# Moving the transposes of the rounded gated activations, for all but the last token tile, from the tensor engine to DMA transposes of a bf16 copy

A Trainium2 kernel in raw Bass, reviewed for correctness before it was run.

## The reference

~~~python
import numpy as np
import jax
import jax.numpy as jnp
def _softmax(x, axis=-1):
    return jax.nn.softmax(x, axis=axis)
def _gelu(x):
    return jax.nn.gelu(x, approximate=True)
def _silu(x):
    return jax.nn.silu(x)
def _sigmoid(x):
    return jax.nn.sigmoid(x)
def _layernorm(x, axis=-1, eps=1e-05):
    m = jnp.mean(x, axis=axis, keepdims=True)
    v = jnp.var(x, axis=axis, keepdims=True)
    return (x - m) / jnp.sqrt(v + eps)
def _scatter_add(tgt, idx, src, axis=0):
    return tgt.at[idx].add(src)
def _segment_sum(src, seg, n):
    return jax.ops.segment_sum(src, seg, n)
kernel_name = 'mk_xattn_ffn_d1_seqx_r8_2c07eb'
def setup_inputs(seed: int=0):
    np.random.seed(seed)
    _w = jnp.asarray
    def _rec_inputs():
        import jax
        import jax.numpy as jnp
        _rk = jax.random.key(seed)
        x = 7.22e-05 + 1 * jax.random.normal(jax.random.fold_in(_rk, 1), (16, 56, 256), jnp.float32)
        _lenS = 56 - jax.random.randint(jax.random.fold_in(_rk, 7), (16,), 0, max(1, 56 // 4) + 1, jnp.int32)
        _lenS2 = 1500 - jax.random.randint(jax.random.fold_in(_rk, 8), (16,), 0, max(1, 1500 // 4) + 1, jnp.int32)
        _ctx_512P = jax.random.normal(jax.random.fold_in(_rk, 11), (16, 16, 64), jnp.float32)
        _ctx_512c = jax.random.dirichlet(jax.random.fold_in(_rk, 511), 0.3 * jnp.ones((16,), jnp.float32), (16, 1500))
        _ctx_512t = jnp.einsum('bsk,bkd->bsd', _ctx_512c, _ctx_512P)
        _ctx_512t = _ctx_512t * jax.lax.rsqrt(jnp.mean(jnp.square(_ctx_512t)) + 1e-12) * 0.953939
        ctx_512 = -0.000514642 + 1.00011 * (_ctx_512t + 0.3 * jax.random.normal(jax.random.fold_in(_rk, 611), (16, 1500, 64), jnp.float32))
        return (x, ctx_512)
    x, ctx_512 = _rec_inputs()
    def _L0_xattn_setup():
        import jax, jax.numpy as jnp
        import numpy as np
        B, S, H, NH, L = (2, 256, 256, 16, 64)
        HD = H // NH
        key = jax.random.key(seed)
        k1, k2, k3, k4, k5 = jax.random.split(key, 5)
        scale = 0.02
        return {'q': jax.random.normal(k1, (B, S, H), dtype=jnp.float32), 'latent_kv': jax.random.normal(k2, (B, S, L), dtype=jnp.float32), 'Wq': jax.random.normal(k3, (H, H), dtype=jnp.float32) * scale, 'Wkv_expand': jax.random.normal(k4, (2 * H, L), dtype=jnp.float32) * scale, 'Wout': jax.random.normal(k5, (H, H), dtype=jnp.float32) * scale}
    _L0_xattn_all = _L0_xattn_setup()
    _L0_xattn_in = {k: v for k, v in _L0_xattn_all.items() if k in ('Wq', 'Wkv_expand', 'Wout')}
    del _L0_xattn_all
    def _L0_ffn_setup():
        import jax, jax.numpy as jnp
        import numpy as np
        EPS = 1e-05
        def _quant_weight(w):
            scale = jnp.mean(jnp.abs(w)) + EPS
            wq = jnp.clip(jnp.round(w / scale), -1.0, 1.0)
            return (wq, scale)
        def _quant_act(x):
            s = jnp.max(jnp.abs(x), axis=-1, keepdims=True) / 127.0 + EPS
            xq = jnp.clip(jnp.round(x / s), -128.0, 127.0)
            return (xq, s)
        def _qlinear(x, w):
            wq, ws = _quant_weight(w)
            xq, xs = _quant_act(x)
            y = jnp.einsum('bsi,oi->bso', xq, wq)
            return y * xs * ws
        key = jax.random.key(seed)
        k1, k2, k3, k4 = jax.random.split(key, 4)
        H, I = (256, 1024)
        x = jax.random.normal(k1, (4, 512, H), dtype=jnp.float32)
        w_gate = jax.random.normal(k2, (I, H), dtype=jnp.float32) * (1.0 / np.sqrt(H))
        w_up = jax.random.normal(k3, (I, H), dtype=jnp.float32) * (1.0 / np.sqrt(H))
        w_down = jax.random.normal(k4, (H, I), dtype=jnp.float32) * (1.0 / np.sqrt(I))
        return {'x': x, 'w_gate': w_gate, 'w_up': w_up, 'w_down': w_down}
    _L0_ffn_all = _L0_ffn_setup()
    _L0_ffn_in = {k: v for k, v in _L0_ffn_all.items() if k in ('w_gate', 'w_up', 'w_down')}
    del _L0_ffn_all
    return {'x': x, 'ctx_512': ctx_512, 'L0_xattn_Wq': _L0_xattn_in['Wq'], 'L0_xattn_Wkv_expand': _L0_xattn_in['Wkv_expand'], 'L0_xattn_Wout': _L0_xattn_in['Wout'], 'L0_ffn_w_gate': _L0_ffn_in['w_gate'], 'L0_ffn_w_up': _L0_ffn_in['w_up'], 'L0_ffn_w_down': _L0_ffn_in['w_down']}
def reference(x, ctx_512, L0_xattn_Wq, L0_xattn_Wkv_expand, L0_xattn_Wout, L0_ffn_w_gate, L0_ffn_w_up, L0_ffn_w_down):
    import jax
    import jax.numpy as jnp
    def _L0_xattn_ref(q, latent_kv, Wq, Wkv_expand, Wout):
        import jax, jax.numpy as jnp
        import numpy as np
        B, S, H, NH, L = (2, 256, 256, 16, 64)
        HD = H // NH
        b, sq, _ = q.shape
        sk = latent_kv.shape[1]
        qp = q @ Wq.T
        kv = latent_kv @ Wkv_expand.T
        k, v = jnp.split(kv, 2, axis=-1)
        qh = qp.reshape(b, sq, NH, HD).transpose(0, 2, 1, 3)
        kh = k.reshape(b, sk, NH, HD).transpose(0, 2, 1, 3)
        vh = v.reshape(b, sk, NH, HD).transpose(0, 2, 1, 3)
        inv_sqrt_d = 1.0 / jnp.sqrt(jnp.float32(HD))
        scores = jnp.einsum('bhqd,bhkd->bhqk', qh, kh) * inv_sqrt_d
        causal = jnp.tril(jnp.ones((sq, sk), dtype=bool))
        scores = jnp.where(causal, scores, jnp.finfo(scores.dtype).min)
        attn = jax.nn.softmax(scores, axis=-1)
        out = jnp.einsum('bhqk,bhkd->bhqd', attn, vh)
        out = out.transpose(0, 2, 1, 3).reshape(b, sq, H)
        return out @ Wout.T
    def _L0_ffn_ref(x, w_gate, w_up, w_down):
        import jax, jax.numpy as jnp
        import numpy as np
        EPS = 1e-05
        def _quant_weight(w):
            scale = jnp.mean(jnp.abs(w)) + EPS
            wq = jnp.clip(jnp.round(w / scale), -1.0, 1.0)
            return (wq, scale)
        def _quant_act(x):
            s = jnp.max(jnp.abs(x), axis=-1, keepdims=True) / 127.0 + EPS
            xq = jnp.clip(jnp.round(x / s), -128.0, 127.0)
            return (xq, s)
        def _qlinear(x, w):
            wq, ws = _quant_weight(w)
            xq, xs = _quant_act(x)
            y = jnp.einsum('bsi,oi->bso', xq, wq)
            return y * xs * ws
        gate = jax.nn.silu(_qlinear(x, w_gate))
        up = _qlinear(x, w_up)
        return _qlinear(gate * up, w_down)
    x = x + _L0_xattn_ref(_layernorm(x, axis=-1), ctx_512, L0_xattn_Wq, L0_xattn_Wkv_expand, L0_xattn_Wout)
    x = x + _L0_ffn_ref(_layernorm(x, axis=-1), L0_ffn_w_gate, L0_ffn_w_up, L0_ffn_w_down)
    return x
_drawn_inputs = setup_inputs
def setup_inputs(seed=0):
    import zlib
    import numpy as np
    out = dict(_drawn_inputs(seed))
    spreads = {}
    factors = {'L0_xattn_Wq': 62.609}
    for name, (base, spread) in spreads.items():
        noise = np.random.default_rng([zlib.crc32(name.encode()), seed]).standard_normal(out[name].shape)
        drawn = base * np.exp(spread * noise) if base else spread * noise
        out[name] = jnp.asarray(drawn.astype(out[name].dtype))
    for name, factor in factors.items():
        out[name] = (out[name] * factor).astype(out[name].dtype)
    return out
~~~

## The kernel before

This version passed the check below.

Parts that the change does not touch are left out, as marked.

~~~python
from contextlib import ExitStack
from concourse import mybir
F32, BF16, F16 = mybir.dt.float32, mybir.dt.bfloat16, mybir.dt.float16
ALU = mybir.AluOpType
ACT = mybir.ActivationFunctionType
AX_X = mybir.AxisListType.X
P = 128
EPS = 1e-5
NEG = -3.0e38
MAGIC = 1.5 * 2.0 ** 23
CODED = MAGIC + 0x4600
NT_SLOT0 = 8
GU0 = NT_SLOT0
HT0 = GU0 + 2
DN0 = HT0 + 1
OP_SLOTS = [3, 4, 5, 6, 7, 9, 10]
AMAX_SLOTS = [4, 5, 6, 7, 8, 10, 11]
XQ_SLOTS = [6, 6, 8, 10, 11, 12, 13]
LN1_SLOTS = {-1: [1, 2, 3, 4, 5], 0: [], 1: [6], 2: [], 3: []}
ABS_SLOTS = {(0, 'scalar'): [0], (1, 'scalar'): [1], (3, 'scalar'): [2]}
MEAN_SLOTS = [1, 4, 4]
ROUND_SLOTS = [1, 2, 4, 4, 4, 6]
SIGN_SLOTS = [3, 4, 5, 5, 5, 7]
WARM_PRODUCTS = 6
WARM_MORE = {}
X_PARTS = [(0, 1), (1, 3), (3, 7)]
SYNC_LOADS = ['x0', 'ctx0', 'ctx1', 'hold0', 'x1', 'x2', 'hold1', 'f0', 'wo0', 'f1', 'f2']
ACT_LOADS = ['wkv0', 'ctx2', 'ctx3', 'wq0', 'tables']
K_FIRST, K_REST, K_ALL = (0, 1), (1, 4), (0, 4)
MISC_JOBS = {-1: [('wkvT', 0), ('ctxT', 0), ('wqT', 0), ('k', 0, (0, 1), (0, 1)), ('ctxT', 1), ('xT', 0), ('wkvT', 1), ('q', 0, 1),
# ... lines 31 to 37 left out
VECTOR_READS = [('k', 0, (0, 1), (0, 1)), ('v', 2), ('k', 0, (1, 4), (0,)), ('xT', 4), ('xT', 2), ('woT', 0), ('xT', 0)]
SUM_TILES = [5, 6]
AT_BEHIND = [3, 5, 8]
SUB_BEHIND = {0: 1, 1: 3, 2: 13, 3: 3}
WIDE = [('k', 0, K_FIRST, (0, 1)), ('k', 0, K_REST, (0,)), ('k', 0, K_REST, (1,))]
KEY_GROUPS = [[], [(0, 2), (2, 4)]]
WIDENINGS = {0: [], 1: [(1, 0, 1)], 2: [(1, 1, 0), (1, 1, 1)], 3: [(1, 0, 0)], 4: [], 5: []}
ROUNDER = [('gpsimd', 'gpsimd'), ('gpsimd', 'gpsimd'), ('gpsimd', 'gpsimd'), ('gpsimd', 'gpsimd'), ('gpsimd', 'gpsimd'),
 ('vector', 'gpsimd'), ('vector', 'vector')]
FINISHER = ['gpsimd', 'gpsimd', 'gpsimd', 'gpsimd', 'vector', 'gpsimd', 'vector']
def xattn_ffn(nc, x, ctx_512, wq, wkv, wout, w_gate, w_up, w_down, out):
    B, S, C = x.shape
    L = ctx_512.shape[2]
    I = w_gate.shape[0]
    HD = 16
    R = 3
    NB = 4
    NH = C // HD
    T = B * S
    NT = T // P
    HALVES = C // P
    NP = B // 2
    PJ = NP // 2
    Q = 64
    RH = 2
    NG4 = 4
    HV = HD + 1
    CT = RH * S
    KT = PJ * 2 * S
    VB = 4
    NC8 = I // P
    GC = 512
    NG = I // GC
    HC = GC // P
    WN = I * C
    WF = WN // P
    PIECE = 1024
    NPIECE = WF // PIECE
    SCALE = float(HD) ** -0.5
    assert T % P == 0 and S <= Q and HALVES == 2 and NG == 2 and KT <= 512 and NT == 7 and L == Q and NP == GU0
    SLOTS = DN0 + NT
    OP_AT = {s: t for t, s in enumerate(OP_SLOTS)}
    AMAX_AT = {s: t for t, s in enumerate(AMAX_SLOTS)}
    for slots in (OP_SLOTS, AMAX_SLOTS, MEAN_SLOTS, ROUND_SLOTS, SIGN_SLOTS):
        assert slots == sorted(slots)
    assert len(OP_AT) == len(AMAX_AT) == NT
    DV = 1
    assert [t for s in sorted(LN1_SLOTS) for t in LN1_SLOTS[s]] == list(range(DV, NT)) and max(LN1_SLOTS) <= OP_SLOTS[0]
    K_JOBS = [job for s in sorted(MISC_JOBS) for job in MISC_JOBS[s] if job[0] == "k"]
    Q_JOBS = [job for s in sorted(MISC_JOBS) for job in MISC_JOBS[s] if job[0] == "q"]
    misc = {s: list(MISC_JOBS.get(s, [])) for s in range(-1, SLOTS)}
    for w in range(3):
        misc[MEAN_SLOTS[w]] += [("mean", w)]
    for t in range(NT):
        misc[XQ_SLOTS[t]] += [("xqT", t)]
    def ht_halves(t):
        return [("ht", t, 0), ("ht", t, 1)] if t == NT - 1 else [("ht", t, None)]
    misc_no = {job: n for n, job in enumerate(misc[-1])}
    for s in range(SLOTS):
        at_jobs = [("aT", s - 2)] if 0 <= s - 2 < NP - 1 else []
        tr_jobs = [("tr", s - 1, 0), ("tr", s - 1, 1)] if 0 <= s - 1 < NP else []
        op_jobs = [("op", OP_AT[s])] if s in OP_AT else []
        pv_jobs = [("pv", s - 1)] if 0 <= s - 1 < NP else []
        ht_jobs = ht_halves(s - HT0) if 0 <= s - HT0 < NT else []
        dn_jobs = [("dn", s - DN0)] if 0 <= s - DN0 < NT else []
        at_last = [("aT", NP - 1)] if s == NP else []
        first_jobs = tr_jobs + at_jobs if s in AT_BEHIND else at_jobs + tr_jobs
        last_jobs = dn_jobs + ht_jobs if s == HT0 + NT - 1 else ht_jobs + dn_jobs
        for job in first_jobs + misc[s] + op_jobs + pv_jobs + at_last + last_jobs:
            misc_no[job] = len(misc_no)
    def reader(job):
        return "vector" if job in VECTOR_READS else "scalar"
    with ExitStack() as ctx:
        def sb(name, shape, dt=F32):
            return ctx.enter_context(nc.sbuf_tensor(name, shape, dt))
        def sem(name):
            return ctx.enter_context(nc.semaphore(name))
# ... lines 115 to 136 left out
        ident = sb("ident", [P, P])
        ident_h = sb("ident_h", [P, P], F16)
        sel = sb("sel", [P, Q], BF16)
        causal = sb("causal", [P, S], BF16)
# ... lines 141 to 154 left out
        amax = sb("amax", [P, 2, NT])
        s_tok = sb("s_tok", [P, 2, NT])
        r_tok = sb("r_tok", [P, 2, NT])
        s_out = sb("s_out", [P, 3, NT])
        asum = sb("asum", [P, 3])
        w_scale = sb("w_scale", [P, 3])
        w_inv = sb("w_inv", [P, 3])
        tern = sb("tern", [P, 3, WF], BF16)
        warm = tern[:, 0, 0:512]
        wT = sb("wT", [P, 2, NC8, HALVES, P], BF16)
        wdT = sb("wdT", [P, HALVES, NC8, P], BF16)
        h_sb = sb("h_sb", [P, 3, I])
        hT = sb("hT", [P, 2, NC8, P], BF16)
        o_sb = k_wide[:, 0, :, :, :].rearrange("p f h k -> p (f h k)").rearrange("p (t c) -> p t c", t=NT)
        g_sb = wf_sb[:, 0, :].rearrange("p (n i) -> p n i", n=2)
        h_int = wf_sb[:, 1, :].rearrange("p (n c i) -> p n c i", n=2, c=NG)
        SC = ctx.enter_context(nc.psum_tensor("sc", [P, 4, 512], F32))
        MI = [ctx.enter_context(nc.psum_tensor(f"bank{i}", [P, 512], F32)) for i in range(NB)]
        x_in = [sem(f"x_in{i}") for i in range(len(X_PARTS))]
        ctx_in = sem("ctx_in")
        wkv_in, wq_in, wo_in = sem("wkv_in"), sem("wq_in"), sem("wo_in")
        wf_in = [sem(f"wf_in{i}") for i in range(3)]
        wt_in = [sem(f"wt_in{i}") for i in range(3)]
        out_done = sem("out_done")
        const_ready = sem("const_ready")
# ... lines 180 to 186 left out
        veps_first, rstd_first, xn_first = sem("veps_first"), sem("rstd_first"), sem("xn_first")
        kw_ready = [[sem(f"kw_ready{c}{g}") for g in range(len(KEY_GROUPS[c]))] for c in range(2)]
        misc_written = sem("misc_written")
        misc_read = [sem(f"misc_read{i}") for i in range(NB)]
        scores_written, sub_ready = sem("scores_written"), sem("sub_ready")
        rden_ready = sem("rden_ready")
        veps_ready, negm_ready, rstd_ready = sem("veps_ready"), sem("negm_ready"), sem("rstd_ready")
        y_ready = sem("y_ready")
        yint_ready = sem("yint_ready")
        asum_ready = [sem(f"asum_ready{w}") for w in range(3)]
        w_inv_ready = sem("w_inv_ready")
        w_int_ready, tern_ready = sem("w_int_ready"), sem("tern_ready")
        gu_written, silu_ready, h_ready = sem("gu_written"), sem("silu_ready"), sem("h_ready")
        gu_scale_ready = sem("gu_scale_ready")
        table_in_ready = sem("table_in_ready")
        warm_ready = sem("warm_ready")
        o_ready = sem("o_ready")
        r_ready = sem("r_ready")
        hint_ready = {(e, c): sem(f"hint_{e}{c}") for e in ("gpsimd", "vector", "scalar") for c in range(NG)}
        def rounded(t, c):
            e = ROUNDER[t][c]
            return hint_ready[e, c], sum(ROUNDER[i][c] == e for i in range(t + 1))
        def wait_read(eng, *jobs):
            for bank in range(NB):
                counts = [misc_no[j] // NB + 1 for j in jobs if misc_no[j] % NB == bank]
                if counts:
                    eng.wait_ge(misc_read[bank], max(counts))
        def misc_read_at(job):
            return misc_read[misc_no[job] % NB], misc_no[job] // NB + 1
        def finished(t):
            if FINISHER[t] == "vector":
                return misc_read_at(("dn", t))
            return o_ready, FINISHER[:t + 1].count("gpsimd")
        CONSTS = ["ident", "minus_half", "head_mask", "sel", "causal", "ident_h"]
        def const(eng, name):
            eng.wait_ge(const_ready, CONSTS.index(name) + 1)
        def x_part(t):
            return next(i for i, (a, b) in enumerate(X_PARTS) if a <= t < b)
        def widen(eng, ops, c, hf, g):
            j0, j1 = KEY_GROUPS[c][g]
            cols = slice(2 * S * j0, 2 * S * j1)
            n = 2 * S * (j1 - j0)
            const(eng, "head_mask")
            wait_read(eng, *[job for job in K_JOBS if job[1] == c and job[2][0] <= j0 < job[2][1] and hf in job[3]])
            ops.tensor_tensor(k_wide[:, c, hf, :, cols], kT[:, c, hf, None, cols].to_broadcast([P, RH, n]),
                              head_mask[:, 0:RH, None].to_broadcast([P, RH, n]),
                              ALU.mult).then_inc(kw_ready[c][g], 1)
        x_v = x.rearrange("b s c -> (b s) c").rearrange("(t p) c -> p t c", p=P)
        out_v = out.rearrange("b s c -> (b s) c").rearrange("(t p) c -> p t c", p=P)
        def round_h(eng, ops, engine, t, c):
            if ROUNDER[t][c] != engine:
                return
            eng.wait_ge(r_ready, t + 1)
            if t >= 2:
                eng.wait_ge(misc_written, misc_no[("ht", t - 2, None)] + 1)
            ops.tensor_scalar(h_int[:, t % 2, c, :], h_sb[:, t % 3, GC * c:GC * c + GC], r_tok[:, 1, t:t + 1], CODED,
                              ALU.mult, ALU.add).then_inc(hint_ready[engine, c], 1)
        block = ctx.enter_context(nc.Block())
        def load(eng, name):
            kind, i = (name[:-1], int(name[-1])) if name[-1].isdigit() else (name, 0)
            if kind == "hold":
                eng.wait_ge((wkv_in, x_in[1])[i], 16)
                return
            if kind == "x":
                a, b = X_PARTS[i]
                eng.dma_start(x_sb[:, a:b, :], x_v[:, a:b, :]).then_inc(x_in[i], 16)
            elif kind == "ctx":
                eng.dma_start(ctx_sb[S // 2 * i:S // 2 * i + S // 2, :, :],
                              ctx_512[i::4, 0:S, :].rearrange("b (k e) l -> k b (e l)", e=2)).then_inc(ctx_in, 16)
            elif kind == "wkv":
                eng.dma_start(wkv_sb[:, :, :], wkv.rearrange("(p o) c -> p o c", o=4)).then_inc(wkv_in, 16)
            elif kind == "wq":
                eng.dma_start(wq_sb[:, :, :], wq.rearrange("(o p) c -> p o c", p=P)).then_inc(wq_in, 16)
            elif kind == "wo":
                eng.dma_start(wo_sb[:, :, :], wout.rearrange("(o p) c -> p o c", p=P)).then_inc(wo_in, 16)
            else:
                w = (w_gate, w_up, w_down)[i]
                eng.dma_start(wf_sb[:, i, :].rearrange("p (a c) -> p a c", c=w.shape[1]),
                              w.rearrange("(a p) c -> p a c", p=P)).then_inc(wf_in[i], 16)
        def read_misc(eng, copy, job):
            n = misc_no[job]
            kind, i = job[0], job[1]
            bank = MI[n % NB]
            eng.wait_ge(misc_written, n + 1)
            if kind == "wkvT":
                last = copy(wkvT[:, C * i:C * i + C], bank[:, 0:C])
            elif kind == "ctxT":
                last = copy(ctxT[:, KT // 2 * i:KT // 2 * i + KT // 2].rearrange("l (k e) -> l e k", e=2),
# ... lines 275 to 295 left out
            elif kind in ("wqT", "woT"):
                last = copy((wqT if kind == "wqT" else woT)[:, :, :],
                            bank[:, :].rearrange("p (i o) -> p i o", i=HALVES))
            elif kind == "xT":
                last = copy(xnT[:, :, P * i:P * i + P], bank[:, 0:C].rearrange("p (i o) -> p i o", i=HALVES))
            elif kind == "q":
                p0, p1 = job[1:]
                last = copy(qT[:, :, 2 * p0:2 * p1, 0:S],
                            bank[:, 0:HALVES * 2 * S * (p1 - p0)].rearrange("p (i b q) -> p i b q", i=HALVES, q=S), scale=SCALE)
            elif kind == "v":
                eng.wait_ge(pads_ready, 1)
                for par in range(2):
                    last = copy(v_wide[:, VB * i:VB * i + VB, :, HV * par:HV * par + HD],
                                bank[:, :].rearrange("p (b h d) -> p b h d", b=VB, d=HD),
                                scale=parity_mask[:, par:par + 1])
            elif kind == "mean":
                last = copy(w_scale[:, i:i + 1], bank[:, 0:1], bias=EPS)
            elif kind == "tr":
                if i >= 2:
                    eng.wait_ge(misc_written, misc_no[("pv", i - 2)] + 1)
                n0 = 4 * 2 * S * job[2]
                last = nc.scalar.activation(pT[:, i % 2, n0:n0 + 4 * 2 * S].rearrange("p (m b q) -> p m b q", m=4, b=2),
                                            bank[:, :].rearrange("p (m b q) -> p m b q", m=4, b=2)[:, :, :, 0:S], ACT.Exp)
            elif kind == "aT":
                last = copy(attnT[:, :, 2 * S * i:2 * S * i + 2 * S].rearrange("p i (b q) -> p i b q", b=2),
                            bank[:, 0:C].rearrange("p (i b q) -> p i b q", i=HALVES, b=2)[:, :, :, 0:S])
            elif kind == "xqT":
                codes = bank[:, :].bitcast(F16)[:, 0:C].rearrange("p (i o) -> p i o", i=HALVES)
                last = copy(xqT[:, i, :, :], codes, scale=256.0, bias=-1536.0)
            elif kind == "ht":
                if i >= 2:
                    eng.wait_ge(misc_written, misc_no[("dn", i - 2)] + 1)
                c0, c1 = (0, NC8) if job[2] is None else (HC * job[2], HC * job[2] + HC)
                codes = bank[:, :].bitcast(F16)[:, 0:P * (c1 - c0)]
                last = copy(hT[:, i % 2, c0:c1, :], codes.rearrange("p (c q) -> p c q", q=P), scale=256.0, bias=-1536.0)
            last.then_inc(misc_read[n % NB], 1)
        @block.sync
        def _(sp):
            for name in SYNC_LOADS:
                load(sp, name)
            for w in range(3):
                dst = wT[:, w, :, :, :].rearrange("p a k o -> p (a k) o") if w < 2 else \
                    wdT[:, :, :, :].rearrange("p k c o -> p (k c) o")
                sp.wait_ge(tern_ready, NPIECE * (w + 1))
                sp.dma_start_transpose(dst, tern[:, w, :]).then_inc(wt_in[w], 16)
            for t in range(NT):
                sp.wait_ge(*finished(t))
                sp.dma_start(out_v[:, t, :], o_sb[:, t, :]).then_inc(out_done, 16)
            sp.wait_ge(out_done, 16 * NT)
        @block.gpsimd
        def _(pool):
            def done(ins):
                ins.then_inc(const_ready, 1)
            def diagonal(ap, base, cols):
                return nc.gpsimd.affine_select(out=ap, in_=ap, compare_op=ALU.not_equal, fill=1.0, base=base,
                                               pattern=[[-1, cols]], channel_multiplier=1)
            own = sem("pool_chain")
            n = [0]
            def link(ins):
                n[0] += 1
                ins.then_inc(own, 1)
# ... lines 357 to 391 left out
            def first_layer_norm(s):
                for t in LN1_SLOTS.get(s, []):
                    moments_to_factors(t)
                    power(t)
                    if t >= 4:
                        pool.wait_ge(misc_written, misc_no[("xT", t - 4)] + 1)
                    normalise(t, t, xn_sb[:, t % 4, :], xn_ready)
            for t in range(DV):
# ... lines 400 to 437 left out
            def round_tokens(s):
                if s in AMAX_AT:
                    t = AMAX_AT[s]
                    pool.wait_ge(y_ready, t + 1)
                    if t >= 2:
                        pool.wait_ge(misc_written, misc_no[("xqT", t - 2)] + 1)
                    nc.gpsimd.tensor_scalar(y_int[:, t % 2, :], y_sb[:, t % 2, :], r_tok[:, 0, t:t + 1], CODED,
                                            ALU.mult, ALU.add).then_inc(yint_ready, 1)
# ... lines 446 to 457 left out
            def add_residual(s):
                t = s - DN0
                if 0 <= t < NT and FINISHER[t] != "vector":
                    wait_read(pool, ("dn", t))
                    nc.gpsimd.tensor_tensor(o_sb[:, t, :], o_sb[:, t, :], x_sb[:, t, :],
                                            ALU.add).then_inc(o_ready, 1)
# ... lines 464 to 486 left out
        def _(act):
            def load_tables(function):
                nc.scalar.activation(table_out[:, :], table_in[:, :], function)
            for name in ACT_LOADS:
                if name == "tables":
                    act.wait_ge(table_in_ready, 1)
                    load_tables(ACT.Exp)
                else:
                    load(act, name)
            def copy(dst, src, scale=1.0, bias=0.0):
                return nc.scalar.activation(dst, src, ACT.Copy, scale=scale, bias=bias)
            for job in misc[-1]:
# ... lines 499 to 514 left out
            def sum_magnitudes(s):
                for w in ABS_SLOTS.get((s, "scalar"), []):
                    act.wait_ge(wf_in[w], 16)
                    nc.scalar.activation(tern[:, w, :], wf_sb[:, w, :], ACT.Abs,
                                         accum_out=asum[:, w:w + 1]).then_inc(asum_ready[w], 1)
            def ternary_signs(s):
                for i in range(3 * NPIECE):
                    if s == SIGN_SLOTS[i]:
                        act.wait_ge(w_int_ready, i + 1)
                        w, c = divmod(i, NPIECE)
                        cols = slice(PIECE * c, PIECE * c + PIECE)
                        nc.scalar.activation(tern[:, w, cols], wf_sb[:, w, cols], ACT.Sign,
                                             bias=minus_magic[:, :]).then_inc(tern_ready, 1)
            def read_sum(s):
                if s in OP_AT and OP_AT[s] in SUM_TILES:
                    t = OP_AT[s]
                    n = misc_no[("op", t)]
                    act.wait_ge(stats_ready, NT + t + 1)
                    copy(x_sb[:, t, :], MI[n % NB][:, 0:C]).then_inc(misc_read[n % NB], 1)
            def silu_gate(s, c):
                t = s - GU0
                if 0 <= t < NT:
                    act.wait_ge(gu_scale_ready, t + 1)
                    j = 4 * t + 2 * c
                    act.wait_ge(gu_written, j + 1)
                    if t >= 2:
                        act.wait_ge(h_ready, NG * (t - 2) + c + 1)
                    nc.scalar.activation(g_sb[:, t % 2, GC * c:GC * c + GC], SC[:, j % 4, :], ACT.Silu,
                                         scale=s_out[:, 0, t:t + 1]).then_inc(silu_ready, 1)
            def round_gated(s, c):
                t = s - GU0
                if 0 <= t < NT and ROUNDER[t][c] == "scalar":
                    act.wait_ge(r_ready, t + 1)
                    if t >= 2:
                        act.wait_ge(misc_written, misc_no[("ht", t - 2, None)] + 1)
                    copy(h_int[:, t % 2, c, :], h_sb[:, t % 3, GC * c:GC * c + GC], scale=r_tok[:, 1, t:t + 1],
                         bias=CODED).then_inc(hint_ready["scalar", c], 1)
            def read_gated(s):
                if 0 <= s - HT0 < NT:
                    read_misc(act, copy, ht_halves(s - HT0)[0])
            def scale_down_product(s):
                t = s - DN0
                if 0 <= t < NT and FINISHER[t] != "vector":
                    n = misc_no[("dn", t)]
                    act.wait_ge(misc_written, n + 1)
                    act.wait_ge(dn_scale_ready, t + 1)
                    nc.scalar.activation(o_sb[:, t, :], MI[n % NB][:, 0:C], ACT.Copy,
                                         scale=s_out[:, 2, t:t + 1]).then_inc(misc_read[n % NB], 1)
            for s in range(NT_SLOT0):
                if s not in AT_BEHIND:
                    read_attention(s - 2)
                exponentials(s)
                if s in AT_BEHIND:
                    read_attention(s - 2)
                read_misc_banks(s, 0, None)
                read_sum(s)
                ternary_signs(s)
                sum_magnitudes(s)
            for s in range(NT_SLOT0, SLOTS):
                if s == NT_SLOT0 and s not in AT_BEHIND:
                    read_attention(s - 2)
                exponentials(s)
                if s == NT_SLOT0 and s in AT_BEHIND:
                    read_attention(s - 2)
                read_misc_banks(s, 0, None)
                silu_gate(s, 0)
                if s == NT_SLOT0:
                    read_attention(s - 1)
                silu_gate(s, 1)
                read_sum(s)
                read_gated(s)
                scale_down_product(s)
                round_gated(s - 1, 0)
                round_gated(s - 1, 1)
        @block.vector
        def _(dve):
            def copy(dst, src, scale=None, bias=None):
                if bias is not None:
                    return nc.vector.tensor_scalar(dst, src, 1.0 if scale is None else scale, bias, ALU.mult, ALU.add)
                if scale is not None:
                    return nc.vector.tensor_scalar(dst, src, scale, 1.0, ALU.mult, ALU.mult)
                return nc.vector.tensor_copy(dst, src)
            nc.vector.memset(table_in[:, :], 0.0).then_inc(table_in_ready, 1)
            nc.vector.memset(warm[:, :], 0.0).then_inc(warm_ready, 1)
# ... lines 599 to 647 left out
            def subtract_maxima(s):
                u = s
                if u < NP:
                    dve.wait_ge(max_ready, u + 1)
                    if u >= R:
                        dve.wait_ge(misc_written, misc_no[("tr", u - R, 1)] + 1)
                    nc.vector.tensor_tensor(shifted[:, u % R, :, 0:S].rearrange("p (g h) k -> p g h k", g=NG4),
                                            scores_of(),
# ... lines 656 to 658 left out
            def divide_by_sums(u):
                if 0 <= u < NP:
                    n = misc_no[("pv", u)]
                    sums = MI[n % NB][:, 0:NH * HV].rearrange("p (h d) -> p h d", h=NH)
                    dve.wait_ge(misc_written, n + 1)
                    nc.vector.reciprocal(rden[:, u % 2, :, None], sums[:, :, HD:HV]).then_inc(rden_ready, 1)
                    dve.wait_ge(rden_ready, u + 1)
                    if u >= 2:
                        dve.wait_ge(misc_written, misc_no[("aT", u - 2)] + 1)
                    nc.vector.tensor_tensor(attn[:, u % 2, :].rearrange("p (h d) -> p h d", h=NH), sums[:, :, 0:HD],
                                            rden[:, u % 2, :, None].to_broadcast([P, NH, HD]),
# ... lines 670 to 673 left out
            def add_attention(s):
                if s in OP_AT and OP_AT[s] not in SUM_TILES:
                    t = OP_AT[s]
                    n = misc_no[("op", t)]
                    dve.wait_ge(misc_written, n + 1)
                    nc.vector.tensor_tensor(x_sb[:, t, :], MI[n % NB][:, 0:C], x_sb[:, t, :],
                                            ALU.add).then_inc(misc_read[n % NB], 1)
            def second_stats(s):
                if s in OP_AT:
                    t = OP_AT[s]
                    if t in SUM_TILES:
                        n = misc_no[("op", t)]
                        dve.wait_ge(misc_written, n + 1)
                        nc.vector.bn_stats(stats[:, NT + t, :], MI[n % NB][:, 0:C]).then_inc(stats_ready, 1)
                    else:
# ... lines 689 to 717 left out
            def gate_times_up(s, c):
                t = s - GU0
                if 0 <= t < NT:
                    j = 4 * t + 2 * c + 1
                    cols = slice(GC * c, GC * c + GC)
                    dve.wait_ge(gu_written, j + 1)
                    dve.wait_ge(silu_ready, NG * t + c + 1)
                    if t >= 3:
                        dve.wait_ge(*rounded(t - 3, c))
                    nc.vector.scalar_tensor_tensor(h_sb[:, t % 3, cols], SC[:, j % 4, :], s_out[:, 1, t:t + 1],
                                                   g_sb[:, t % 2, cols], ALU.mult, ALU.mult).then_inc(h_ready, 1)
            def gated_maxima(s):
                t = s - GU0
                if 0 <= t < NT:
                    dve.wait_ge(h_ready, NG * (t + 1))
                    nc.vector.tensor_reduce(amax[:, 1, t:t + 1], h_sb[:, t % 3, :], axis=AX_X, op=ALU.max,
                                            apply_absolute_value=True).then_inc(h_amax_ready, 1)
# ... lines 735 to 752 left out
            def add_down_product(s):
                t = s - DN0
                if 0 <= t < NT:
                    if FINISHER[t] != "vector":
                        return
                    n = misc_no[("dn", t)]
                    dve.wait_ge(misc_written, n + 1)
                    dve.wait_ge(dn_scale_ready, t + 1)
                    nc.vector.scalar_tensor_tensor(o_sb[:, t, :], MI[n % NB][:, 0:C], s_out[:, 2, t:t + 1],
# ... lines 762 to 799 left out
        def _(pe):
            def mm(*a, **k):
                return nc.tensor.matmul(*a, **k)
            def take_bank(job):
                n = misc_no[job]
                if n >= NB:
                    pe.wait_ge(misc_read[n % NB], n // NB)
                return MI[n % NB]
            def write_values(i):
# ... lines 809 to 814 left out
                for b in range(VB):
                    c0 = S * (VB * i + b)
                    for half in range(2):
                        rows = slice(Q * half, Q * half + Q)
                        for par in range(2):
                            last = mm(both[half][Q * par:Q * par + Q, P * b:P * b + P], ctxT[rows, c0:c0 + Q],
                                      wv[rows, par, :, :], start=True, stop=True)
                            if b == VB - 1 and par == 1:
                                last.then_inc(misc_written, 1)
            def write_misc(job):
                kind, i = job[0], job[1]
# ... lines 826 to 851 left out
                elif kind in ("wqT", "woT"):
                    pe.wait_ge(wq_in if kind == "wqT" else wo_in, 16)
                    w = wq_sb if kind == "wqT" else wo_sb
                    for a in range(HALVES):
# ... lines 856 to 879 left out
                elif kind == "xqT":
# ... lines 881 to 883 left out
                    for a in range(HALVES):
                        last = nc.tensor.transpose(bank[:, :].bitcast(F16)[:, P * a:P * a + P],
                                                   codes[:, 2 * P * a:2 * P * a + 2 * P:2], ident_h[:, :])
                last.then_inc(misc_written, 1)
            def scores(s):
                u = s
# ... lines 890 to 897 left out
                wait_read(pe, *[job for job in Q_JOBS if job[1] == u])
                wait_read(pe, *[job for job in WIDE if job[1] == c and job[2][0] <= j < job[2][1]])
                for g, (j0, _) in enumerate(KEY_GROUPS[c]):
                    if j0 == j:
# ... lines 902 to 916 left out
            def transpose_scores(s):
                u = s - 1
                if 0 <= u < NP:
                    pe.wait_ge(sub_ready, u + 1)
                    for r in range(2):
                        bank = take_bank(("tr", u, r))
                        for m in range(4):
                            h0 = NH // 2 * r + 2 * m
                            last = nc.tensor.transpose(bank[:, P * m:P * m + P],
                                                       shifted[:, u % R, h0:h0 + 2, :].rearrange("p h k -> p (h k)"),
                                                       ident[:, :])
                        last.then_inc(misc_written, 1)
            def products_with_v(s):
                u = s - 1
                if 0 <= u < NP:
                    bank = take_bank(("pv", u))
                    wait_read(pe, ("tr", u, 0), ("tr", u, 1), ("v", u // 2))
                    for m in range(NH // 2):
                        g, hf = divmod(m, 2)
                        jp = NG4 * hf + g
                        for par in range(2):
                            c0 = 2 * S * m + S * par
                            last = mm(bank[Q * par:Q * par + Q, 2 * HV * jp:2 * HV * jp + 2 * HV], pT[:, u % 2, c0:c0 + Q],
                                      v_wide[:, 2 * u + par, jp, :], start=True, stop=True)
                    last.then_inc(misc_written, 1)
            def transpose_attention(u):
                if 0 <= u < NP:
                    bank = take_bank(("aT", u))
                    wait_read(pe, ("pv", u))
                    for a in range(HALVES):
                        last = nc.tensor.transpose(bank[:, P * a:P * a + P], attn[:, u % 2, P * a:P * a + P], ident[:, :])
                    last.then_inc(misc_written, 1)
            def gate_up(s, c):
                t = s - GU0
                if 0 <= t < NT:
                    for w in range(2):
# ... lines 953 to 961 left out
                        for a in range(HALVES):
                            last = mm(SC[:, j % 4, :], xqT[:, t, a, :], wT[:, w, HC * c:HC * c + HC, a, :],
                                      start=(a == 0), stop=(a == HALVES - 1))
                        last.then_inc(gu_written, 1)
# ... lines 966 to 976 left out
            def output_projection(s):
                if s in OP_AT:
                    t = OP_AT[s]
                    need = (P * (t + 1) - 1) // (2 * S)
                    pe.wait_ge(x_in[x_part(t)], 16)
                    bank = take_bank(("op", t))
                    wait_read(pe, ("woT", 0), *[("aT", u) for u in range(need + 1)])
                    whole = t in SUM_TILES
                    if whole:
                        mm(bank[:, 0:C], ident[:, :], x_sb[:, t, :], start=True, stop=False)
                    for a in range(HALVES):
                        last = mm(bank[:, 0:C], attnT[:, a, P * t:P * t + P], woT[:, a, :],
                                  start=(a == 0 and not whole), stop=(a == HALVES - 1))
                    last.then_inc(misc_written, 1)
            def transpose_gated(s):
                t = s - HT0
                if 0 <= t < NT:
                    jobs = ht_halves(t)
                    for h in range(NG):
                        if h < len(jobs):
                            codes_out = take_bank(jobs[h])[:, :].bitcast(F16)
                        pe.wait_ge(*rounded(t, h))
                        codes = h_int[:, t % 2, h, :].bitcast(F16)
                        for c in range(HC):
                            c0 = P * c + (GC * h if len(jobs) == 1 else 0)
                            last = nc.tensor.transpose(codes_out[:, c0:c0 + P], codes[:, 2 * P * c:2 * P * c + 2 * P:2],
                                                       ident_h[:, :])
                        if h >= NG - len(jobs):
                            last.then_inc(misc_written, 1)
            def down_projection(s):
                t = s - DN0
                if 0 <= t < NT:
                    bank = take_bank(("dn", t))
                    if t == 0:
                        pe.wait_ge(wt_in[2], 16)
                    for c in range(NC8):
                        if c % HC == 0 and c // HC < len(ht_halves(t)):
                            wait_read(pe, ht_halves(t)[c // HC])
                        last = mm(bank[:, 0:C], hT[:, t % 2, c, :], wdT[:, :, c, :],
                                  start=(c == 0), stop=(c == NC8 - 1))
                    last.then_inc(misc_written, 1)
            for s in range(NT_SLOT0):
                scores(s)
                if s not in AT_BEHIND:
                    transpose_attention(s - 2)
                transpose_scores(s)
                if s in AT_BEHIND:
                    transpose_attention(s - 2)
                misc_products(s)
                output_projection(s)
                products_with_v(s)
            for s in range(NT_SLOT0, SLOTS):
                if s == NT_SLOT0 and s not in AT_BEHIND:
                    transpose_attention(s - 2)
                transpose_scores(s)
                if s == NT_SLOT0 and s in AT_BEHIND:
                    transpose_attention(s - 2)
                misc_products(s)
# ... lines 1035 to 1039 left out
                gate_up(s, 1)
                if s == HT0 + NT - 1:
                    down_projection(s)
                    transpose_gated(s)
# ... lines 1044 to 1046 left out
_INS = ["x", "ctx_512", "L0_xattn_Wq", "L0_xattn_Wkv_expand", "L0_xattn_Wout",
        "L0_ffn_w_gate", "L0_ffn_w_up", "L0_ffn_w_down"]
_OUTS = [((16, 56, 256), "float32")]
def kernel(**inputs):
# ... lines 1051 to 1056 left out
    for name in _INS:
        a = _np.ascontiguousarray(inputs[name])
        arrays[f"in_{name}_dram"] = a
        args.append(nc.dram_tensor(f"in_{name}_dram", a.shape, _mybir.dt.from_np(a.dtype), kind="ExternalInput").ap())
    for i, (shape, dtype) in enumerate(_OUTS):
        dt = _mybir.dt.from_np(_np.dtype(dtype))
        args.append(nc.dram_tensor(f"out_{i}_dram", shape, dt, kind="ExternalOutput").ap())
# ... lines 1064 to 1067 left out
~~~

## The change

The feed-forward tail spends tensor-engine time, PSUM banks and ScalarE reads on transposing the integer codes of `gate * up` for every token tile. For tiles 0 to 5, ScalarE now subtracts `CODED` from `h_int` and writes exact integers into a double-buffered bf16 tile `h_codes`. The sync queue then transposes that tile straight into `hT` with `dma_start_transpose`, and output stores are interleaved between the transposes. The last tile keeps the split tensor-engine path, because there the DMA latency would lie on the critical path.

~~~diff
--- before.py
+++ after.py
@@ -12,8 +12,9 @@
 NT_SLOT0 = 8
 GU0 = NT_SLOT0
 HT0 = GU0 + 2
 DN0 = HT0 + 1
+NARROW0 = HT0 - 1
 OP_SLOTS = [3, 4, 5, 6, 7, 9, 10]
 AMAX_SLOTS = [4, 5, 6, 7, 8, 10, 11]
 XQ_SLOTS = [6, 6, 8, 10, 11, 12, 13]
 LN1_SLOTS = {-1: [1, 2, 3, 4, 5], 0: [], 1: [6], 2: [], 3: []}
@@ -90,9 +91,9 @@
         misc[MEAN_SLOTS[w]] += [("mean", w)]
     for t in range(NT):
         misc[XQ_SLOTS[t]] += [("xqT", t)]
     def ht_halves(t):
-        return [("ht", t, 0), ("ht", t, 1)] if t == NT - 1 else [("ht", t, None)]
+        return [("ht", t, 0), ("ht", t, 1)] if t == NT - 1 else []
     misc_no = {job: n for n, job in enumerate(misc[-1])}
     for s in range(SLOTS):
         at_jobs = [("aT", s - 2)] if 0 <= s - 2 < NP - 1 else []
         tr_jobs = [("tr", s - 1, 0), ("tr", s - 1, 1)] if 0 <= s - 1 < NP else []
@@ -163,8 +164,9 @@
         warm = tern[:, 0, 0:512]
         wT = sb("wT", [P, 2, NC8, HALVES, P], BF16)
         wdT = sb("wdT", [P, HALVES, NC8, P], BF16)
         h_sb = sb("h_sb", [P, 3, I])
+        h_codes = sb("h_codes", [P, 2, I], BF16)
         hT = sb("hT", [P, 2, NC8, P], BF16)
         o_sb = k_wide[:, 0, :, :, :].rearrange("p f h k -> p (f h k)").rearrange("p (t c) -> p t c", t=NT)
         g_sb = wf_sb[:, 0, :].rearrange("p (n i) -> p n i", n=2)
         h_int = wf_sb[:, 1, :].rearrange("p (n c i) -> p n c i", n=2, c=NG)
@@ -197,8 +199,9 @@
         w_inv_ready = sem("w_inv_ready")
         w_int_ready, tern_ready = sem("w_int_ready"), sem("tern_ready")
         gu_written, silu_ready, h_ready = sem("gu_written"), sem("silu_ready"), sem("h_ready")
         gu_scale_ready = sem("gu_scale_ready")
+        codes_ready, ht_in = sem("codes_ready"), sem("ht_in")
         table_in_ready = sem("table_in_ready")
         warm_ready = sem("warm_ready")
         o_ready = sem("o_ready")
         r_ready = sem("r_ready")
@@ -237,9 +240,9 @@
             if ROUNDER[t][c] != engine:
                 return
             eng.wait_ge(r_ready, t + 1)
             if t >= 2:
-                eng.wait_ge(misc_written, misc_no[("ht", t - 2, None)] + 1)
+                eng.wait_ge(codes_ready, t - 1)
             ops.tensor_scalar(h_int[:, t % 2, c, :], h_sb[:, t % 3, GC * c:GC * c + GC], r_tok[:, 1, t:t + 1], CODED,
                               ALU.mult, ALU.add).then_inc(hint_ready[engine, c], 1)
         block = ctx.enter_context(nc.Block())
         def load(eng, name):
@@ -324,9 +327,9 @@
                 last = copy(xqT[:, i, :, :], codes, scale=256.0, bias=-1536.0)
             elif kind == "ht":
                 if i >= 2:
                     eng.wait_ge(misc_written, misc_no[("dn", i - 2)] + 1)
-                c0, c1 = (0, NC8) if job[2] is None else (HC * job[2], HC * job[2] + HC)
+                c0, c1 = HC * job[2], HC * job[2] + HC
                 codes = bank[:, :].bitcast(F16)[:, 0:P * (c1 - c0)]
                 last = copy(hT[:, i % 2, c0:c1, :], codes.rearrange("p (c q) -> p c q", q=P), scale=256.0, bias=-1536.0)
             last.then_inc(misc_read[n % NB], 1)
         @block.sync
@@ -337,11 +340,20 @@
                 dst = wT[:, w, :, :, :].rearrange("p a k o -> p (a k) o") if w < 2 else \
                     wdT[:, :, :, :].rearrange("p k c o -> p (k c) o")
                 sp.wait_ge(tern_ready, NPIECE * (w + 1))
                 sp.dma_start_transpose(dst, tern[:, w, :]).then_inc(wt_in[w], 16)
-            for t in range(NT):
+            def store(t):
                 sp.wait_ge(*finished(t))
                 sp.dma_start(out_v[:, t, :], o_sb[:, t, :]).then_inc(out_done, 16)
+            for t in range(NT - 1):
+                sp.wait_ge(codes_ready, t + 1)
+                if t >= 2:
+                    sp.wait_ge(misc_written, misc_no[("dn", t - 2)] + 1)
+                sp.dma_start_transpose(hT[:, t % 2, :, :], h_codes[:, t % 2, :]).then_inc(ht_in, 16)
+                if t >= 2:
+                    store(t - 2)
+            for t in range(NT - 3, NT):
+                store(t)
             sp.wait_ge(out_done, 16 * NT)
         @block.gpsimd
         def _(pool):
             def done(ins):
@@ -545,14 +557,23 @@
                 t = s - GU0
                 if 0 <= t < NT and ROUNDER[t][c] == "scalar":
                     act.wait_ge(r_ready, t + 1)
                     if t >= 2:
-                        act.wait_ge(misc_written, misc_no[("ht", t - 2, None)] + 1)
+                        act.wait_ge(codes_ready, t - 1)
                     copy(h_int[:, t % 2, c, :], h_sb[:, t % 3, GC * c:GC * c + GC], scale=r_tok[:, 1, t:t + 1],
                          bias=CODED).then_inc(hint_ready["scalar", c], 1)
             def read_gated(s):
-                if 0 <= s - HT0 < NT:
-                    read_misc(act, copy, ht_halves(s - HT0)[0])
+                if s - HT0 == NT - 1:
+                    read_misc(act, copy, ht_halves(NT - 1)[0])
+            def narrow_codes(s):
+                t = s - NARROW0
+                if 0 <= t < NT - 1:
+                    for c in range(NG):
+                        act.wait_ge(*rounded(t, c))
+                    if t >= 2:
+                        act.wait_ge(ht_in, 16 * (t - 1))
+                    copy(h_codes[:, t % 2, :].rearrange("p (c i) -> p c i", c=NG), h_int[:, t % 2, :, :],
+                         bias=-CODED).then_inc(codes_ready, 1)
             def scale_down_product(s):
                 t = s - DN0
                 if 0 <= t < NT and FINISHER[t] != "vector":
                     n = misc_no[("dn", t)]
@@ -582,8 +603,9 @@
                     read_attention(s - 1)
                 silu_gate(s, 1)
                 read_sum(s)
                 read_gated(s)
+                narrow_codes(s)
                 scale_down_product(s)
                 round_gated(s - 1, 0)
                 round_gated(s - 1, 1)
         @block.vector
@@ -989,29 +1011,28 @@
                                   start=(a == 0 and not whole), stop=(a == HALVES - 1))
                     last.then_inc(misc_written, 1)
             def transpose_gated(s):
                 t = s - HT0
-                if 0 <= t < NT:
+                if t == NT - 1:
                     jobs = ht_halves(t)
                     for h in range(NG):
-                        if h < len(jobs):
-                            codes_out = take_bank(jobs[h])[:, :].bitcast(F16)
+                        codes_out = take_bank(jobs[h])[:, :].bitcast(F16)
                         pe.wait_ge(*rounded(t, h))
                         codes = h_int[:, t % 2, h, :].bitcast(F16)
                         for c in range(HC):
-                            c0 = P * c + (GC * h if len(jobs) == 1 else 0)
-                            last = nc.tensor.transpose(codes_out[:, c0:c0 + P], codes[:, 2 * P * c:2 * P * c + 2 * P:2],
+                            last = nc.tensor.transpose(codes_out[:, P * c:P * c + P], codes[:, 2 * P * c:2 * P * c + 2 * P:2],
                                                        ident_h[:, :])
-                        if h >= NG - len(jobs):
-                            last.then_inc(misc_written, 1)
+                        last.then_inc(misc_written, 1)
             def down_projection(s):
                 t = s - DN0
                 if 0 <= t < NT:
                     bank = take_bank(("dn", t))
                     if t == 0:
                         pe.wait_ge(wt_in[2], 16)
+                    if t < NT - 1:
+                        pe.wait_ge(ht_in, 16 * (t + 1))
                     for c in range(NC8):
-                        if c % HC == 0 and c // HC < len(ht_halves(t)):
+                        if c % HC == 0 and t == NT - 1:
                             wait_read(pe, ht_halves(t)[c // HC])
                         last = mm(bank[:, 0:C], hT[:, t % 2, c, :], wdT[:, :, c, :],
                                   start=(c == 0), stop=(c == NC8 - 1))
                     last.then_inc(misc_written, 1)
~~~

## The check

The check is the build for the chip, then a run in the instruction-level simulator with its race detector on. The run must end, and the outputs must be finite and agree with the reference within bounds. The ways it can end:

A. it passes
B. a data race: two accesses to the same memory (SBUF, PSUM or DRAM) that nothing orders, a PSUM bank conflict among them
C. a semaphore race: a wait that different increments can meet, or an increment or clear that is not ordered with a wait and can change what the wait sees
D. deadlock or hang: instructions wait on each other for ever, whether the build finds the cycle, the simulator stops, or the run times out
E. NaN or inf turns up in an output or on the way
F. wrong values: finite, but they differ from the reference by more than the check allows
G. a read of memory that was never written or still holds another tile's data, or an access out of bounds
H. the build refuses the kernel: no space, an operand or instruction that the hardware rules do not allow, or a check of the builder such as low-precision accumulation
I. the chip stops the program with an error

## The review, before the run

**`ht_in`, the riskiest place.** One semaphore counts six DMA transposes, `dma_start_transpose(hT[:, t % 2, :, :], h_codes[:, t % 2, :]).then_inc(ht_in, 16)`. It is waited on at intermediate values: `pe.wait_ge(ht_in, 16 * (t + 1))` in `down_projection` and `act.wait_ge(ht_in, 16 * (t - 1))` in `narrow_codes`. These waits name one transfer only if transfer t+1 cannot be in flight before transfer t has landed.

Before transfer t+1, SP waits for:
- `codes_ready >= t + 2`, which is `narrow_codes` of t+1. That in turn waited for `ht_in >= 16 * t`, so transfers 0..t-1.
- `misc_written` of `("dn", t - 1)`, which also covers only transfers up to t-1.
- `finished(t - 2)`, from the store issued just before.

None of these covers transfer t. The simplest case is t=0. Transfer 0 follows `codes_ready >= 1` and transfer 1 follows `codes_ready >= 2`, with no `ht_in` or `dn` wait in between. Both may be in flight when PE waits for 16, and eight increments from each would also make 16.

The Trainium skill's page "DMA: Bandwidth & Descriptors" says completion is not FIFO per issuing engine. It asks for one semaphore per in-flight slot. The older code keeps to this: `x_in`, `wf_in` and `wt_in` are lists with one semaphore per transfer, and `out_done` is waited on only at its full total. `ht_in` breaks that pattern. Two semaphores indexed by `t % 2` would fix it: transfer t already waits for `dn` of t-2, which consumed the earlier transfer of that slot.

**`codes_ready`.** ACT alone increments it, six times in order. The rounders wait for t-1, which is narrow(t-2); for t=6 that is 5, narrow(4). SP waits for t+1, at most 6. Safe.

**`h_int`.** The narrow waits on `rounded(t, c)` for both halves, and reuse waits on `codes_ready`. The last tile is still read by PE behind `rounded`. Safe.

**`h_codes` and `hT`.** Two slots each. The intended distances are right: narrow(t) after transfer t-2, transfer t after dn(t-2), and the last tile's copies after dn(4). The ones that rest on `ht_in` inherit its ambiguity.

**`misc_no` and banks.** `ht_halves` is empty for t<6, so numbering and PE order shrink together. The tail becomes dn3, dn4, dn5, ht(6,0), ht(6,1), dn6, which matches PE's order at slots 14 to 17. `take_bank` still serialises each bank. No visible reference to `("ht", t, None)` remains.

**Deadlock.** ACT at slot s now waits for `rounded(s - 9)` before `scale_down_product(s)`; earlier it waited, through PE, for tile s-10. Pool's `add_residual(s)` waits for that scale-down. If Pool ran `add_residual(s)` ahead of rounding tile s-9, this would be a cycle. Pool's loop is not shown, so a small risk stays. SP's stores 0..3 wait only on older tiles, and stores 4..6 come after all the transposes. All seven are issued.

**Layout.** The weight transposes use the same call: block c of [128, 128] lands as `dst[q, c, o] = src[o, 128c + q]`. That is what `hT[:, t % 2, c, :]` needs against `wdT[:, :, c, :]`.

**Numerics.** `CODED` is 12600832, exact in fp32. Subtracting it from n + `CODED` is exact, and |n| ≤ 127 fits bf16. The result equals the old `256x - 1536` decoding.

**Space and reads.** `h_codes` adds 4 KiB per partition, and the visible tensors leave room. It is fully written before each transfer.

Least trust: the shared `ht_in` with intermediate waits while two transposes may be outstanding.

A 30%, B 5%, C 54%, D 5%, E 0.5%, F 2%, G 0.5%, H 2.5%, I 0.5%

Forecast: C

## The result

The version failed with a semaphore race.

~~~text
SemaphoreRace: SP (I-72) increments semaphore 155:ht_in from 16 to 32 and is not ordered after PE (I-1790)'s wait for it >= 16, which can be met by SP (I-70) (incremented it to 16) and also by this update: on hardware the wait may pass after either.
~~~

## The repair

A later version passed the same check. Against the failing version:

~~~diff
--- before.py
+++ after.py
@@ -194,19 +194,19 @@
         rden_ready = sem("rden_ready")
         veps_ready, negm_ready, rstd_ready = sem("veps_ready"), sem("negm_ready"), sem("rstd_ready")
         y_ready = sem("y_ready")
         yint_ready = sem("yint_ready")
         asum_ready = [sem(f"asum_ready{w}") for w in range(3)]
         w_inv_ready = sem("w_inv_ready")
         w_int_ready, tern_ready = sem("w_int_ready"), sem("tern_ready")
         gu_written, silu_ready, h_ready = sem("gu_written"), sem("silu_ready"), sem("h_ready")
         gu_scale_ready = sem("gu_scale_ready")
-        codes_ready, ht_in = sem("codes_ready"), sem("ht_in")
+        codes_ready, ht_in = sem("codes_ready"), [sem(f"ht_in{i}") for i in range(2)]
         table_in_ready = sem("table_in_ready")
         warm_ready = sem("warm_ready")
         o_ready = sem("o_ready")
         r_ready = sem("r_ready")
         hint_ready = {(e, c): sem(f"hint_{e}{c}") for e in ("gpsimd", "vector", "scalar") for c in range(NG)}
         def rounded(t, c):
             e = ROUNDER[t][c]
             return hint_ready[e, c], sum(ROUNDER[i][c] == e for i in range(t + 1))
         def wait_read(eng, *jobs):
@@ -342,19 +342,19 @@
                 sp.wait_ge(tern_ready, NPIECE * (w + 1))
                 sp.dma_start_transpose(dst, tern[:, w, :]).then_inc(wt_in[w], 16)
             def store(t):
                 sp.wait_ge(*finished(t))
                 sp.dma_start(out_v[:, t, :], o_sb[:, t, :]).then_inc(out_done, 16)
             for t in range(NT - 1):
                 sp.wait_ge(codes_ready, t + 1)
                 if t >= 2:
                     sp.wait_ge(misc_written, misc_no[("dn", t - 2)] + 1)
-                sp.dma_start_transpose(hT[:, t % 2, :, :], h_codes[:, t % 2, :]).then_inc(ht_in, 16)
+                sp.dma_start_transpose(hT[:, t % 2, :, :], h_codes[:, t % 2, :]).then_inc(ht_in[t % 2], 16)
                 if t >= 2:
                     store(t - 2)
             for t in range(NT - 3, NT):
                 store(t)
             sp.wait_ge(out_done, 16 * NT)
         @block.gpsimd
         def _(pool):
             def done(ins):
                 ins.then_inc(const_ready, 1)
@@ -564,19 +564,19 @@
             def read_gated(s):
                 if s - HT0 == NT - 1:
                     read_misc(act, copy, ht_halves(NT - 1)[0])
             def narrow_codes(s):
                 t = s - NARROW0
                 if 0 <= t < NT - 1:
                     for c in range(NG):
                         act.wait_ge(*rounded(t, c))
                     if t >= 2:
-                        act.wait_ge(ht_in, 16 * (t - 1))
+                        act.wait_ge(ht_in[t % 2], 16 * (t // 2))
                     copy(h_codes[:, t % 2, :].rearrange("p (c i) -> p c i", c=NG), h_int[:, t % 2, :, :],
                          bias=-CODED).then_inc(codes_ready, 1)
             def scale_down_product(s):
                 t = s - DN0
                 if 0 <= t < NT and FINISHER[t] != "vector":
                     n = misc_no[("dn", t)]
                     act.wait_ge(misc_written, n + 1)
                     act.wait_ge(dn_scale_ready, t + 1)
                     nc.scalar.activation(o_sb[:, t, :], MI[n % NB][:, 0:C], ACT.Copy,
@@ -1023,19 +1023,19 @@
                                                        ident_h[:, :])
                         last.then_inc(misc_written, 1)
             def down_projection(s):
                 t = s - DN0
                 if 0 <= t < NT:
                     bank = take_bank(("dn", t))
                     if t == 0:
                         pe.wait_ge(wt_in[2], 16)
                     if t < NT - 1:
-                        pe.wait_ge(ht_in, 16 * (t + 1))
+                        pe.wait_ge(ht_in[t % 2], 16 * (t // 2 + 1))
                     for c in range(NC8):
                         if c % HC == 0 and t == NT - 1:
                             wait_read(pe, ht_halves(t)[c // HC])
                         last = mm(bank[:, 0:C], hT[:, t % 2, c, :], wdT[:, :, c, :],
                                   start=(c == 0), stop=(c == NC8 - 1))
                     last.then_inc(misc_written, 1)
             for s in range(NT_SLOT0):
                 scores(s)
                 if s not in AT_BEHIND:
~~~

## Why

**The fault.** Six DMA transposes in the sync engine's loop share one semaphore: `sp.dma_start_transpose(hT[:, t % 2, :, :], h_codes[:, t % 2, :]).then_inc(ht_in, 16)`. Two other engines wait on it at intermediate counts. PE has `pe.wait_ge(ht_in, 16 * (t + 1))` in `down_projection`, and ScalarE has `act.wait_ge(ht_in, 16 * (t - 1))` in `narrow_codes`. Such a count names one transfer only if the next one cannot add to the semaphore before the counted transfer has landed.

**Reading the message.** Each trip adds 16 from zero, so the update to 16 (I-70) is the transfer of t = 0, and the update from 16 to 32 (I-72) is the transfer of t = 1. PE's wait has the value 16 × (t + 1), which is 16 only for t = 0. I-1790 is therefore the wait before the first down projection.

**Why nothing orders them.** Before transfer 1, SP waits for `codes_ready` at 2. That follows `narrow_codes` for tile 1, which waits on no `ht_in` because of `if t >= 2`. The `dn` wait is also behind `if t >= 2`, and so is the store. So transfer 1 can add to `ht_in` while transfer 0 is unfinished and PE has not passed its wait. A mixture of increments from both transfers can then reach 16.

**Later trips.** The pattern repeats. Transfer t + 1 waits for `("dn", t - 1)`, not for the PE wait of tile t. ScalarE's wait for tile 2 has the value 16 and is just as open to transfer 1. The message names only the PE wait.

**The repair.** It makes `ht_in` a list of two, increments `ht_in[t % 2]`, and changes both waits to count within one slot. Transfer t now raises its semaphore from 16 × (t // 2) to 16 × (t // 2 + 1).

- PE waits for 16, 16, 32, 32, 48, 48 for t = 0 to 5. The next increment of the same semaphore is transfer t + 2. SP issues that only after `sp.wait_ge(misc_written, misc_no[("dn", t - 2)] + 1)`, evaluated at t + 2, so after down projection t. PE's wait comes before that product in PE's order.
- ScalarE waits for 16, 16, 32, 32 for t = 2 to 5, which is transfer t − 2. The next increment is transfer t, which follows `codes_ready` at t + 1. The narrowing of tile t raises that count after its own wait.

Every wait on `ht_in` can now be met by one set of increments only. This is a cure, not a way to quiet the checker: each count now proves that one particular transfer has landed. All four changed lines belong to it, and nothing else was changed. The later version passed the same check, so the layout, numerics, space and wait order of the new path needed no further change to pass.

**Not settled.** The failing run stopped at the race. It does not show whether its values would have been wrong.

## On a chip

It can do harm on a chip: with both transposes in flight, the wait for 16 may pass before the first has landed, so PE may multiply `hT` bytes that the transfer has not yet written, and ScalarE's wait can likewise let it overwrite `h_codes` still being read. This rests on the Trainium skill's page "DMA: Bandwidth & Descriptors", which reports stale reads on trn2 when two DMAs in flight share a semaphore. Whether the timing of this kernel opens that window is not shown.

## The review in hindsight

The review was right on both the letter and the place. The deciding step was to list everything SP waits for before transfer t+1 and find that "None of these covers transfer t". It then took t=0, where neither an `ht_in` wait nor a `dn` wait stands between the two transfers. That is the pair the tool named.

The proposed two semaphores indexed by `t % 2` are the repair that passed. The argument for them gave the `dn` wait, which closes PE's wait; it did not name the `codes_ready` wait, which also puts transfer t after ScalarE's wait in `narrow_codes`.

The doubt about a cycle with Pool's `add_residual` was reasonable with Pool's loop not shown. The passing repair keeps the same order of work on ScalarE and SP, so that doubt is closed.

## What to carry to other kernels

When a change adds a loop of DMAs on one semaphore, ask for each intermediate wait what keeps the next DMA from incrementing before that wait has passed. Buffer waits at distance two do not do this: with two slots, two transfers may be in flight. Give each in-flight slot its own semaphore, count within the slot, and check for every waiting engine that the next DMA on that slot's semaphore is issued only after its wait has passed or the transfers it counts have landed.
